# Attention score matmuls regrouped into eight half-height head pairs, with a new bank completion order for the row maxima and exponentials

A Trainium2 kernel in raw Bass, reviewed for correctness before it was run.

## The reference

~~~python
import numpy as np
import jax
import jax.numpy as jnp
def _softmax(x, axis=-1):
    return jax.nn.softmax(x, axis=axis)
def _gelu(x):
    return jax.nn.gelu(x, approximate=True)
def _silu(x):
    return jax.nn.silu(x)
def _sigmoid(x):
    return jax.nn.sigmoid(x)
def _layernorm(x, axis=-1, eps=1e-05):
    m = jnp.mean(x, axis=axis, keepdims=True)
    v = jnp.var(x, axis=axis, keepdims=True)
    return (x - m) / jnp.sqrt(v + eps)
def _scatter_add(tgt, idx, src, axis=0):
    return tgt.at[idx].add(src)
def _segment_sum(src, seg, n):
    return jax.ops.segment_sum(src, seg, n)
kernel_name = 'mk_xattn_ffn_d1_seqx_r2_861f9f'
def setup_inputs(seed: int=0):
    np.random.seed(seed)
    _w = jnp.asarray
    def _rec_inputs():
        import jax
        import jax.numpy as jnp
        _rk = jax.random.key(seed)
        x = 7.22e-05 + 1 * jax.random.normal(jax.random.fold_in(_rk, 1), (2, 2048, 512), jnp.float32)
        _lenS = 2048 - jax.random.randint(jax.random.fold_in(_rk, 7), (2,), 0, max(1, 2048 // 4) + 1, jnp.int32)
        _lenS2 = 77 - jax.random.randint(jax.random.fold_in(_rk, 8), (2,), 0, max(1, 77 // 4) + 1, jnp.int32)
        _ctx_1024P = jax.random.normal(jax.random.fold_in(_rk, 11), (2, 16, 512), jnp.float32)
        _ctx_1024c = jax.random.dirichlet(jax.random.fold_in(_rk, 511), 0.3 * jnp.ones((16,), jnp.float32), (2, 77))
        _ctx_1024t = jnp.einsum('bsk,bkd->bsd', _ctx_1024c, _ctx_1024P)
        _ctx_1024t = _ctx_1024t * jax.lax.rsqrt(jnp.mean(jnp.square(_ctx_1024t)) + 1e-12) * 0.953939
        ctx_1024 = 4.13588e-05 + 0.999923 * (_ctx_1024t + 0.3 * jax.random.normal(jax.random.fold_in(_rk, 611), (2, 77, 512), jnp.float32))
        return (x, ctx_1024)
    x, ctx_1024 = _rec_inputs()
    def _L0_xattn_setup():
        import jax, jax.numpy as jnp
        import numpy as np
        EMBED_DIM = 512
        NUM_HEADS = 16
        HEAD_DIM = EMBED_DIM // NUM_HEADS
        key = jax.random.key(seed)
        ks = jax.random.split(key, 11)
        s = 1.0 / np.sqrt(EMBED_DIM)
        inp = {'query': jax.random.normal(ks[0], (4, 1024, EMBED_DIM), jnp.float32), 'key': jax.random.normal(ks[1], (4, 1024, EMBED_DIM), jnp.float32), 'value': jax.random.normal(ks[2], (4, 1024, EMBED_DIM), jnp.float32), 'Wq': jax.random.uniform(ks[3], (EMBED_DIM, EMBED_DIM), jnp.float32, -s, s), 'bq': jax.random.uniform(ks[4], (EMBED_DIM,), jnp.float32, -s, s), 'Wk': jax.random.uniform(ks[5], (EMBED_DIM, EMBED_DIM), jnp.float32, -s, s), 'bk': jax.random.uniform(ks[6], (EMBED_DIM,), jnp.float32, -s, s), 'Wv': jax.random.uniform(ks[7], (EMBED_DIM, EMBED_DIM), jnp.float32, -s, s), 'bv': jax.random.uniform(ks[8], (EMBED_DIM,), jnp.float32, -s, s), 'Wo': jax.random.uniform(ks[9], (EMBED_DIM, EMBED_DIM), jnp.float32, -s, s), 'bo': jax.random.uniform(ks[10], (EMBED_DIM,), jnp.float32, -s, s)}
        return inp
    _L0_xattn_all = _L0_xattn_setup()
    _L0_xattn_in = {k: v for k, v in _L0_xattn_all.items() if k in ('Wq', 'bq', 'Wk', 'bk', 'Wv', 'bv', 'Wo', 'bo')}
    del _L0_xattn_all
    def _L0_ffn_setup():
        import jax, jax.numpy as jnp
        import numpy as np
        BLOCK = 16
        _GRID = jnp.array([0.0, 0.5, 1.0, 1.5, 2.0, 3.0, 4.0, 6.0], dtype=jnp.float32)
        _MID = jnp.array([0.25, 0.75, 1.25, 1.75, 2.5, 3.5, 5.0], dtype=jnp.float32)
        def fp4_quant_dequant(x):
            shape = x.shape
            xb = x.reshape(shape[:-1] + (shape[-1] // BLOCK, BLOCK))
            scale = jnp.max(jnp.abs(xb), axis=-1, keepdims=True) / 6.0
            scale = jnp.maximum(scale, jnp.float32(1e-12))
            xn = xb / scale
            idx = jnp.searchsorted(_MID, jnp.abs(xn))
            q = _GRID[idx] * jnp.sign(xn) * scale
            return q.reshape(shape)
        def fp4_linear(x, w):
            xq = fp4_quant_dequant(x)
            wq = fp4_quant_dequant(w)
            return jnp.einsum('bsk,nk->bsn', xq, wq)
        key = jax.random.key(seed)
        k1, k2, k3, k4 = jax.random.split(key, 4)
        H, I = (512, 1408)
        x = jax.random.normal(k1, (4, 2048, H), dtype=jnp.float32)
        w_gate = jax.random.normal(k2, (I, H), dtype=jnp.float32) * 0.02
        w_up = jax.random.normal(k3, (I, H), dtype=jnp.float32) * 0.02
        w_down = jax.random.normal(k4, (H, I), dtype=jnp.float32) * 0.02
        return {'x': x, 'w_gate': w_gate, 'w_up': w_up, 'w_down': w_down}
    _L0_ffn_all = _L0_ffn_setup()
    _L0_ffn_in = {k: v for k, v in _L0_ffn_all.items() if k in ('w_gate', 'w_up', 'w_down')}
    del _L0_ffn_all
    return {'x': x, 'ctx_1024': ctx_1024, 'L0_xattn_Wq': _L0_xattn_in['Wq'], 'L0_xattn_bq': _L0_xattn_in['bq'], 'L0_xattn_Wk': _L0_xattn_in['Wk'], 'L0_xattn_bk': _L0_xattn_in['bk'], 'L0_xattn_Wv': _L0_xattn_in['Wv'], 'L0_xattn_bv': _L0_xattn_in['bv'], 'L0_xattn_Wo': _L0_xattn_in['Wo'], 'L0_xattn_bo': _L0_xattn_in['bo'], 'L0_ffn_w_gate': _L0_ffn_in['w_gate'], 'L0_ffn_w_up': _L0_ffn_in['w_up'], 'L0_ffn_w_down': _L0_ffn_in['w_down']}
def reference(x, ctx_1024, L0_xattn_Wq, L0_xattn_bq, L0_xattn_Wk, L0_xattn_bk, L0_xattn_Wv, L0_xattn_bv, L0_xattn_Wo, L0_xattn_bo, L0_ffn_w_gate, L0_ffn_w_up, L0_ffn_w_down):
    import jax
    import jax.numpy as jnp
    def _L0_xattn_ref(query, key, value, Wq, bq, Wk, bk, Wv, bv, Wo, bo):
        import jax, jax.numpy as jnp
        import numpy as np
        EMBED_DIM = 512
        NUM_HEADS = 16
        HEAD_DIM = EMBED_DIM // NUM_HEADS
        B, T, E = query.shape
        S = key.shape[1]
        H, D = (NUM_HEADS, HEAD_DIM)
        q = (query @ Wq.T + bq).reshape(B, T, H, D).transpose(0, 2, 1, 3)
        k = (key @ Wk.T + bk).reshape(B, S, H, D).transpose(0, 2, 1, 3)
        v = (value @ Wv.T + bv).reshape(B, S, H, D).transpose(0, 2, 1, 3)
        scores = jnp.einsum('bhtd,bhsd->bhts', q, k) / np.sqrt(D)
        causal = jnp.triu(jnp.full((T, S), -jnp.inf, jnp.float32), k=1)
        scores = scores + causal[None, None]
        attn = jax.nn.softmax(scores, axis=-1)
        out = jnp.einsum('bhts,bhsd->bhtd', attn, v)
        out = out.transpose(0, 2, 1, 3).reshape(B, T, E)
        out = out @ Wo.T + bo
        return out
    def _L0_ffn_ref(x, w_gate, w_up, w_down):
        import jax, jax.numpy as jnp
        import numpy as np
        BLOCK = 16
        _GRID = jnp.array([0.0, 0.5, 1.0, 1.5, 2.0, 3.0, 4.0, 6.0], dtype=jnp.float32)
        _MID = jnp.array([0.25, 0.75, 1.25, 1.75, 2.5, 3.5, 5.0], dtype=jnp.float32)
        def fp4_quant_dequant(x):
            shape = x.shape
            xb = x.reshape(shape[:-1] + (shape[-1] // BLOCK, BLOCK))
            scale = jnp.max(jnp.abs(xb), axis=-1, keepdims=True) / 6.0
            scale = jnp.maximum(scale, jnp.float32(1e-12))
            xn = xb / scale
            idx = jnp.searchsorted(_MID, jnp.abs(xn))
            q = _GRID[idx] * jnp.sign(xn) * scale
            return q.reshape(shape)
        def fp4_linear(x, w):
            xq = fp4_quant_dequant(x)
            wq = fp4_quant_dequant(w)
            return jnp.einsum('bsk,nk->bsn', xq, wq)
        gate = fp4_linear(x, w_gate)
        y = fp4_linear(x, w_up)
        h = jax.nn.silu(gate) * y
        return fp4_linear(h, w_down)
    x = x + _L0_xattn_ref(_layernorm(x, axis=-1), ctx_1024, ctx_1024, L0_xattn_Wq, L0_xattn_bq, L0_xattn_Wk, L0_xattn_bk, L0_xattn_Wv, L0_xattn_bv, L0_xattn_Wo, L0_xattn_bo)
    x = x + _L0_ffn_ref(_layernorm(x, axis=-1), L0_ffn_w_gate, L0_ffn_w_up, L0_ffn_w_down)
    return x
_drawn_inputs = setup_inputs
def setup_inputs(seed=0):
    import zlib
    import numpy as np
    out = dict(_drawn_inputs(seed))
    spreads = {}
    factors = {'L0_xattn_bq': 39.22, 'L0_xattn_bk': 64.0, 'L0_xattn_bv': 3.344}
    for name, (base, spread) in spreads.items():
        noise = np.random.default_rng([zlib.crc32(name.encode()), seed]).standard_normal(out[name].shape)
        drawn = base * np.exp(spread * noise) if base else spread * noise
        out[name] = jnp.asarray(drawn.astype(out[name].dtype))
    for name, factor in factors.items():
        out[name] = (out[name] * factor).astype(out[name].dtype)
    return out
~~~

## The kernel before

This version passed the check below.

Parts that the change does not touch are left out, as marked.

~~~python
from collections import namedtuple
from contextlib import ExitStack
import numpy as np
import concourse.bass as bass
from concourse import mybir
F32 = mybir.dt.float32
F32R = mybir.dt.float32r
BF16 = mybir.dt.bfloat16
I16 = mybir.dt.int16
ACT = mybir.ActivationFunctionType
ALU = mybir.AluOpType
AX = mybir.AxisListType
P = 128
B, SEQ, E = 2, 2048, 512
CTX = 77
HEADS, HD = 16, 32
FF = 1408
EC = E // P
FC = FF // P
T = B * SEQ // P
TB = SEQ // P
SCALE = float(HD) ** -0.5
LN_EPS = 1e-5
MASKED = -1.0e30
S_BANKS = 3
S_HEADS = 6
PAIR = 2 * CTX
S_ORDER = [[4 * c + 2 * r + j for c in range(3) for j in range(2)] for r in range(2)] + [[12, 13, 14, 15]]
HALF_HEADS = HEADS // 2
HALF_ROWS = HALF_HEADS * CTX
PV_CHUNKS = -(-HALF_ROWS // P)
VW = HD + 1
def pv_chunk(k):
    lo, hi = k * P, min((k + 1) * P, HALF_ROWS)
    return hi - lo, lo // CTX, (hi - 1) // CTX
PLACED = sum(pv_chunk(k)[2] - pv_chunk(k)[1] + 1 for k in range(PV_CHUNKS))
PV_HEADS = max(pv_chunk(k)[2] - pv_chunk(k)[1] + 1 for k in range(PV_CHUNKS))
BLK = 16
QMAX = 6.0
TINY = 1e-12
TIES_DOWN = 1.0 - 2.0 ** -23
EXP_MASK = 0x7F80
HALF_BIT = 0x0040
ULP_SHIFT = 2.0 ** 22
ULP_FLOOR = 1.5 * ULP_SHIFT
RING = 5
GU_N = 352
GU = FF // GU_N
HQ_GROUPS = [(0, 4), (4, 8), (8, FC)]
SC = FC + EC
SB = SC * P // BLK
def valid(t):
    return not isinstance(t, int) or 0 <= t < T
def reached(value):
    return not isinstance(value, int) or value > 0
def bcast(ap, n):
    return ap.unsqueeze(2).to_broadcast([ap.shape[0], ap.shape[1], n])
def blocks(ap):
    return ap.rearrange("p (b k) -> p b k", k=BLK)
class Part:
    def __init__(self, lo=None, hi=None):
        self.cols = slice(lo, hi)
        self.blocks = slice(lo and lo // BLK, hi and hi // BLK)
ALL = Part()
class Quant:
    def __init__(self, ctx, nc, name, n):
        nb = n // BLK
        sb = lambda s, shape, dt=F32: ctx.enter_context(nc.sbuf_tensor(f"{name}_{s}", shape, dt))
        sem = lambda s: ctx.enter_context(nc.semaphore(f"{name}_{s}"))
# ... lines 70 to 76 left out
    def block_max(self, v, src, part=ALL):
        v.tensor_reduce(self.amax[:, part.blocks], blocks(src[:, part.cols]), AX.X, ALU.max,
                        apply_absolute_value=True).then_inc(self.amax_ready, 1)
    def block_scale(self, v, done, factor=1.0 / QMAX, part=ALL):
        v.wait_ge(self.amax_ready, done)
# ... lines 82 to 109 left out
    def rescale(self, v, done, out, part=ALL):
        v.wait_ge(self.grid_ready, done)
        return v.tensor_tensor(blocks(out[:, part.cols]), blocks(self.z[:, part.cols]),
                               bcast(self.scale[:, part.blocks], BLK), ALU.mult)
def split_matmuls(pe, out, pairs, rhs_slice=None):
    n = len(pairs)
    last = None
    for i, (lh, ll, rh, rl) in enumerate(pairs):
        pe.matmul(out, lh, rh, start=(i == 0), stop=False)
        pe.matmul(out, lh, rl, start=False, stop=False)
        last = pe.matmul(out, ll, rh, start=False, stop=(i == n - 1))
    return last
ROW = 2 * FF
KEPT = 3 * P
ROOM = ROW - KEPT
class Setup:
    def __init__(self, nc):
        with ExitStack() as sctx:
            def row(*tiles):
                sctx.enter_context(nc.sbuf_tensor(f"kept_{tiles[0][0]}", [P, KEPT], F32))
                made = [sctx.enter_context(nc.sbuf_tensor(name, shape, F32)) for name, shape in tiles]
                used = sum(int(np.prod(shape[1:])) for _, shape in tiles)
                sctx.enter_context(nc.sbuf_tensor(f"left_{tiles[0][0]}", [P, ROOM - used], F32))
                return made
            self.w_nat = [row((f"w_nat{i}", [P, EC, E]))[0] for i in range(4)]
            self.wkt, self.wvt = row(("wkt", [P, EC, E]))[0], row(("wvt", [P, EC, E]))[0]
            self.cin, self.ctxT = row(("cin", [CTX, B, E]), ("ctxT", [P, EC, B, CTX]))
            self.bv_all, self.bias_nat = row(("bv_all", [CTX, E]), ("bias_nat", [EC, 2, P]))
class Shared:
    def __init__(self, ctx, nc):
        sb = lambda name, shape, dt=F32: ctx.enter_context(nc.sbuf_tensor(name, shape, dt))
# ... lines 141 to 150 left out
        self.xn_ps = ctx.enter_context(nc.psum_tensor("xn_ps", [P, 512], F32))
        self.x1_stored, self.wd_stored = ctx.enter_context(nc.semaphore("x1_stored")), ctx.enter_context(nc.semaphore("wd_stored"))
GU_PIECES = 2 * FC
PIECES = GU_PIECES + FC
BY_DMA = 3
class FfnInput:
    def __init__(self, ctx, nc, k):
        sb = lambda name, shape: ctx.enter_context(nc.sbuf_tensor(name, shape, F32))
        sem = lambda name: ctx.enter_context(nc.semaphore(name))
# ... lines 160 to 214 left out
    def turned(self, t):
        return self.quant.z[:] if t == 0 else self.k.w_q[:]
    def transpose(self, pe, t):
        pe.wait_ge(self.xq_ready, t + 1)
# ... lines 219 to 232 left out
def attention(nc, keep, k, f, x, ctx_in, Wq, bq, Wk, bk, Wv, bv, Wo, bo, w_gate, w_up, w_down, x1_dram, wd_dram, ws_dram):
    with ExitStack() as ctx:
        sb = lambda name, shape, dt=F32: ctx.enter_context(nc.sbuf_tensor(name, shape, dt))
        ps = lambda name, shape: ctx.enter_context(nc.psum_tensor(name, shape, F32))
        sem = lambda name: keep.enter_context(nc.semaphore(name))
        TP = 3
        ident = k.ident
        ident16 = sb("ident16", [P, P], BF16)
        mask = sb("mask", [P, CTX], BF16)
        vext = sb("vext", [CTX, B, 2, HALF_HEADS, VW])
        wqh, wql = sb("wqh", [P, EC, E], F32R), sb("wql", [P, EC, E], F32R)
        bqc = sb("bqc", [P, EC])
        bkc = sb("bkc", [P, EC])
        bo_all = sb("bo_all", [P, E])
        kbd = sb("kbd", [P, B, EC, 4 * CTX])
        vbd = sb("vbd", [P, B, 2, PV_CHUNKS, PV_HEADS * VW])
        xin, xn, xnh, xnl, w_q, wquant, xn_ps = k.xin, k.xn, k.xnh, k.xnl, k.w_q, k.quant, k.xn_ps
# ... lines 250 to 261 left out
        with ExitStack() as sctx:
            sps = lambda name, shape, dt=F32: sctx.enter_context(nc.psum_tensor(name, shape, dt))
# ... lines 264 to 267 left out
        q = sb("q", [P, E])
        qt = sb("qt", [P, EC, P])
        nsmax = sb("nsmax", [P, HEADS])
        probs = sb("probs", [P, HEADS * CTX])
        probsT = sb("probsT", [P, 2 * PV_CHUNKS, P])
        rsum = sb("rsum", [P, HEADS])
# ... lines 274 to 278 left out
        q_ps = ps("q_ps", [P, 512])
        s_ps = ps("s_ps", [P, S_BANKS, 512])
        o_ps = ps("o_ps", [P, 2, 512])
        w_ps = ps("w_ps", [P, 512])
# ... lines 283 to 294 left out
        q_done, q_copied, qT_done, q_ready = sem("q_done"), sem("q_copied"), sem("qT_done"), sem("q_ready")
        s_done, nsmax_ready, probs_ready = (sem(n) for n in ("s_done", "nsmax_ready", "probs_ready"))
        pT_done, pT_ready = sem("pT_done"), sem("pT_ready")
        pv_done, rsum_ready, att_ready = sem("pv_done"), sem("rsum_ready"), sem("att_ready")
# ... lines 299 to 304 left out
        LAST = T + 1
        LOOPS = [(4, TB), (TB + 1, GU_PIECES - 2), (GU_PIECES, T - 2)]
# ... lines 307 to 320 left out
        def sp_part(sp):
# ... lines 322 to 330 left out
            def load_piece(n):
# ... lines 332 to 335 left out
                if n < GU_PIECES:
                    src = (w_gate, w_up)[n // FC].rearrange("(f p) d -> f p d", p=P)[n % FC]
                    dst = w_in[:, n % 2, :]
                else:
                    c = n - GU_PIECES
                    src = w_down.rearrange("(r p) f -> p r f", p=P)[:, :, c * P:(c + 1) * P]
# ... lines 342 to 355 left out
            def scales_in(n):
                sp.wait_ge(w_rows_stored, 16 * (n - BY_DMA + 1))
                if n > BY_DMA:
                    sp.wait_ge(wq_ready, n)
                sp.dma_start(w_wide[:], ws_dram.rearrange("b c k -> b (c k)").unsqueeze(1).to_broadcast(
                    [P // BLK, BLK, EC * P])).then_inc(w_wide_loaded, 16)
            def grid_transposed(n):
# ... lines 363 to 371 left out
            sp.dma_start(cin[:], ctx_in.rearrange("b s d -> s b d")).then_inc(in_loaded, 16)
            for i, row in enumerate((bq, bk)):
                sp.dma_start(bias_nat[:, i, :], row.rearrange("(c p) -> c p", p=P)).then_inc(in_loaded, 16)
            load(0)
# ... lines 376 to 378 left out
            load_weight(2, Wv)
            sp.dma_start(bv_all[:], bv.rearrange("(a n) -> a n", a=1).to_broadcast(bv_all.shape)).then_inc(bv_loaded, 16)
            sp.dma_start(bo_all[:], bo.rearrange("(a n) -> a n", a=1).to_broadcast(bo_all.shape)).then_inc(rows_loaded, 16)
            load_piece(1)
            load_weight(3, Wo)
# ... lines 384 to 389 left out
            for b in range(B):
                sp.wait_ge(v_ready, b + 1)
                for c in range(PV_CHUNKS):
                    rows, h0, h1 = pv_chunk(c)
                    for h in range(h0, h1 + 1):
                        lo, hi = max(h * CTX, c * P), min((h + 1) * CTX, c * P + rows)
                        sp.dma_start(vbd[lo - c * P:hi - c * P, b, :, c, (h - h0) * VW:(h - h0 + 1) * VW],
                                     vext[lo - h * CTX:hi - h * CTX, b, :, h, :]).then_inc(v_placed[b], 16)
            for a in range(1, T + 2):
                n, t = a + 2, a - 2
# ... lines 400 to 408 left out
                if t >= 0:
                    store(t)
                    if t + RING < T:
                        load(t + RING)
                    else:
                        f.load(sp, t + RING - T, x1_t[t + RING - T])
        def pool_part(pool):
# ... lines 416 to 449 left out
            pool.memset(ident[:], 0.0).then_inc(ident_zero, 1)
            pool.memset(mask[:], 0.0).then_inc(ident_zero, 1)
            pool.wait_ge(ident_zero, 2)
            pool.affine_select(out=ident[:], in_=ident[:], compare_op=ALU.not_equal, fill=1.0, base=0,
                               pattern=[[-1, P]], channel_multiplier=1).then_inc(ident_ready, 1)
            pool.affine_select(out=mask[:], in_=mask[:], compare_op=ALU.is_ge, fill=MASKED, base=0,
                               pattern=[[-1, CTX]], channel_multiplier=1).then_inc(const_ready, 1)
            pool.memset(k.half_neg[:], -0.5).then_inc(const_ready, 1)
            pool.memset(k.eps[:], LN_EPS).then_inc(pool_consts, 1)
            pool.memset(k.minus_one[:], -1.0).then_inc(pool_consts, 1)
            pool.memset(k.over_qmax[:], 1.0 / QMAX).then_inc(pool_consts, 1)
            pool.memset(vext[:, :, :, :, HD:VW], 1.0).then_inc(const_ready, 1)
            pool.memset(kbd[:], 0.0).then_inc(zeroed, 1)
            pool.memset(vbd[:], 0.0).then_inc(zeroed, 1)
            pool.wait_ge(const_ready, 3)
# ... lines 465 to 481 left out
        def pe_part(pe, first_gate, first_up):
            def lows_of(n):
                return max(0, min(n - EC, EC)) + max(0, n - 3 * EC)
            def weight_transposed(i):
                for d in range(EC):
                    n = i * EC + d
                    pe.wait_ge(w_loaded[4 if i == 0 and d >= EC // 2 else i], 16)
                    if n >= TP:
                        pe.wait_ge(wth_ready, n - TP + 1)
# ... lines 491 to 497 left out
            def biases():
                pe.wait_ge(in_loaded, 16 * 3)
                for b in range(B):
                    for c in range(EC):
                        pe.transpose(kp[:, b, c * P:c * P + CTX], cin[:, b, c * P:(c + 1) * P], ident[0:CTX, 0:CTX])
                for i in range(2):
                    last = pe.transpose(s_ps[:, 2, 8 * i:8 * i + EC], bias_nat[:, i, :], ident[0:EC, 0:EC])
                last.then_inc(small_done, 1)
            def keys():
                pe.wait_ge(small_ready, 3)
                pe.wait_ge(wth_ready, EC)
                for c in range(EC):
                    out = kp[:, c // 2, (c % 2) * 256:(c % 2) * 256 + B * CTX]
                    for d in range(EC):
                        last = pe.matmul(out, wkt[:, d, c * P:(c + 1) * P],
# ... lines 513 to 515 left out
            def values(b):
                pe.wait_ge(wth_ready, 3 * EC)
                for d in range(EC):
                    last = pe.matmul(o_ps[0:CTX, b, :], ctxT[:, d, b, :], wvt[:, d, :], start=(d == 0), stop=(d == EC - 1))
                last.then_inc(v_done, 1)
            def project_q(a):
                pe.wait_ge(xnh_ready, a + 1)
                pe.wait_ge(xnl_ready, a + 1)
                if reached(a):
                    pe.wait_ge(q_ready, a)
                else:
                    pe.wait_ge(wth_ready, 2 * EC)
                    pe.wait_ge(wtl_ready, EC)
# ... lines 529 to 543 left out
            def transpose_scales(n):
                pe.wait_ge(wquant.scale_ready, n + 1)
                pe.wait_ge(xnl_ready, min(n, T) if isinstance(n, int) else n)
                pe.transpose(xn_ps[0:E // BLK, 0:P], wquant.scale[:], ident[:]).then_inc(w_rows_done, 1)
            def transpose_att(t):
# ... lines 549 to 552 left out
                    last = pe.transpose(w_ps[:, c * P:(c + 1) * P], att[:, c * P:(c + 1) * P], ident[:])
                last.then_inc(atT_done, 1)
            def transpose_probs(t):
                pe.wait_ge(probs_ready, S_BANKS * (t + 1))
                for i in range(2 * PV_CHUNKS):
                    half, c = divmod(i, PV_CHUNKS)
                    rows = pv_chunk(c)[0]
                    at = half * HALF_ROWS + c * P
                    last = pe.transpose(s_ps[0:rows, i // 4, (i % 4) * P:(i % 4 + 1) * P], probs[:, at:at + rows], ident[:])
                    if i % 4 == 3 or i == 2 * PV_CHUNKS - 1:
                        last.then_inc(pT_done, 1)
            def transpose_xn(t):
                pe.wait_ge(xn_ready, t + 1)
                if isinstance(t, int) and 1 <= t <= 2:
                    pe.wait_ge(wl_ready, 2 * t - 1)
                elif reached(t):
                    pe.wait_ge(w_rows_ready, t - BY_DMA + 1)
                for c in range(EC):
                    last = pe.transpose(xn_ps[:, c * P:(c + 1) * P], xn[:, c * P:(c + 1) * P], ident[:])
                last.then_inc(xnT_done, 1)
            def project_out(t):
                pe.wait_ge(ath_ready, t + 1)
                pe.wait_ge(atl_ready, t + 1)
                split_matmuls(pe, w_ps[:], [(ath[:, c, :], atl[:, c, :], woh[:, c, :], wol[:, c, :])
                                            for c in range(EC)]).then_inc(wo_done, 1)
            def scores(a):
                pe.wait_ge(q_ready, a + 1)
                if reached(a):
                    pe.wait_ge(pT_ready, S_BANKS * a)
                if not reached(a):
                    pe.wait_ge(kbd_ready, 1)
                b = a // TB
                causal = isinstance(a, int) and a % TB == 0
                def masked(out, heads):
                    if causal:
                        pe.matmul(out, ident16[:], mask[:].unsqueeze(1).to_broadcast([P, heads, CTX]), start=True, stop=False)
                for c in range(3):
                    pairs = [s_ps[:, half, c * PAIR:(c + 1) * PAIR] for half in range(2)]
                    for half in range(2):
                        masked(pairs[half], 2)
                    for half in range(2):
                        r = slice(64 * half, 64 * (half + 1))
                        last = pe.matmul(pairs[half], qt[r, c, :], kbd[r, b, c, half * PAIR:(half + 1) * PAIR],
                                         start=not causal, stop=True)
                        if c == 2:
                            last.then_inc(s_done, 1)
                masked(s_ps[:, 2, 0:4 * CTX], 4)
                pe.matmul(s_ps[:, 2, 0:4 * CTX], qt[:, 3, :], kbd[:, b, 3, :],
                          start=not causal, stop=True).then_inc(s_done, 1)
            def probs_v(t):
                pe.wait_ge(pT_ready, S_BANKS * (t + 1))
                if reached(t):
                    pe.wait_ge(att_ready, 2 * t)
                b = t // TB
                if not reached(t):
                    pe.wait_ge(v_placed[0], 16 * PLACED)
                    pe.wait_ge(wth_ready, 4 * EC)
                    pe.wait_ge(wtl_ready, 2 * EC)
                elif isinstance(t, int) and t == 1:
                    pe.wait_ge(v_placed[1], 16 * PLACED)
                for half in range(2):
                    for c in range(PV_CHUNKS):
                        rows, h0, h1 = pv_chunk(c)
                        i = half * PV_CHUNKS + c
                        last = pe.matmul(o_ps[:, half, h0 * VW:(h1 + 1) * VW], probsT[0:rows, i, :],
                                         vbd[0:rows, b, half, c, 0:(h1 - h0 + 1) * VW],
                                         start=(c == 0), stop=(c == PV_CHUNKS - 1), skip_group_check=True)
                    last.then_inc(pv_done, 1)
            def iteration(a, n, down=None):
                if valid(a):
                    project_q(a)
                if isinstance(a, int) and a == 1:
                    transpose_piece(2)
                if valid(a - 2):
                    transpose_att(a - 2)
                if valid(a - 1):
                    transpose_probs(a - 1)
                if valid(a):
                    transpose_q(a)
                if valid(a + 1):
                    transpose_xn(a + 1)
                if isinstance(a, int) and a == T:
# ... lines 635 to 668 left out
        def act_part(act):
# ... lines 670 to 679 left out
            def piece_high(n, down):
                if by_dma(n):
                    act.wait_ge(wq_ready, n + 1)
                else:
                    act.wait_ge(wT_done, n + 1)
                if down:
                    c = n - GU_PIECES
                    if isinstance(c, int) and c >= 2:
                        act.wait_ge(wd_stored, 16 * (c - 1))
                    if not isinstance(c, int):
                        act.wait_ge(wd_stored, 16 * (c - 1))
                    dst = wd_out[:, c % 2, 0, :].rearrange("p (c k) -> p c k", k=P)
                else:
                    dst = k.wguh[:, :, bass.ds(n * P, P)]
                src = w_q if by_dma(n) else xn_ps
                act.activation(dst, src[:].rearrange("p (c k) -> p c k", k=P), ACT.Copy).then_inc(wh_ready, 1)
            def scale_rows(n):
                act.wait_ge(w_rows_done, n - BY_DMA + 1)
                if not isinstance(n, int) or n > BY_DMA:
                    act.wait_ge(w_rows_stored, 16 * (n - BY_DMA))
                act.activation(w_rows[:], xn_ps[0:E // BLK, 0:P], ACT.Copy).then_inc(w_rows_ready, 1)
            def probs_copy(t):
                if reached(t):
                    act.wait_ge(pv_done, 2 * t)
                for bank in range(S_BANKS):
                    n0, n1 = 4 * bank, min(4 * bank + 4, 2 * PV_CHUNKS)
                    act.wait_ge(pT_done, S_BANKS * t + bank + 1)
                    act.activation(probsT[:, n0:n1, :].rearrange("p c k -> p (c k)"), s_ps[:, bank, 0:(n1 - n0) * P],
                                   ACT.Copy).then_inc(pT_ready, 1)
            def xn_high(t):
                act.wait_ge(xnT_done, t + 1)
                if reached(t):
                    act.wait_ge(q_done, t)
                act.activation(xnh[:].rearrange("p c k -> p (c k)"), xn_ps[:], ACT.Copy).then_inc(xnh_ready, 1)
            def exps(t):
                if reached(t):
                    act.wait_ge(pT_done, S_BANKS * t)
                for bank in range(S_BANKS):
                    act.wait_ge(nsmax_ready, S_BANKS * t + bank + 1)
                    for i, h in enumerate(S_ORDER[bank]):
                        at = bank * S_HEADS + i
                        last = act.activation(probs[:, h * CTX:(h + 1) * CTX], s_ps[:, bank, i * CTX:(i + 1) * CTX], ACT.Exp,
                                              bias=nsmax[:, at:at + 1], scale=1.0)
                    last.then_inc(probs_ready, 1)
            def iteration(a, n, down=None):
                down = n - 1 >= GU_PIECES if isinstance(n, int) else down
                if first_input(a, 0):
                    act.wait_ge(xnT_done, T)
                    f.centre(act, 0)
                if first_input(a, 1):
                    f.centre(act, 1)
                if first_input(a, 2):
                    f.centre(act, 2)
                if valid(a):
                    q_copy(a)
                if valid(a - 2):
                    att_high(a - 2)
                if valid(a - 1):
                    probs_copy(a - 1)
                if piece(n):
                    if not isinstance(n, int) or n > BY_DMA:
                        act.wait_ge(grid_t_loaded, 16 * (n - BY_DMA))
                    wquant.shift(act, n + 1)
                if first_input(a, 0):
                    act.wait_ge(grid_t_loaded, 16 * (PIECES - BY_DMA))
                if first_input(a, 0, 1, 2):
                    wquant.shift(act, PIECES + a - T + 2)
                if valid(a + 1):
                    xn_high(a + 1)
                if valid(a):
                    exps(a)
                if by_dma(n - 1):
# ... lines 752 to 766 left out
            weight_high(2)
            piece_high(0, False)
            wquant.shift(act, 2)
            xn_high(1)
            exps(0)
            piece_high(1, False)
            weight_high(3)
            wquant.shift(act, 3)
            piece_high(2, False)
            run(act, iteration, 1)
        def dve_part(dve):
            def att_low(t):
                dve.wait_ge(ath_ready, t + 1)
                if reached(t):
                    dve.wait_ge(wo_done, t)
                dve.tensor_tensor(atl[:].rearrange("p c k -> p (c k)"), w_ps[:],
                                  ath[:].rearrange("p c k -> p (c k)").bitcast(F32), ALU.subtract).then_inc(atl_ready, 1)
            def q_bias(t):
                dve.wait_ge(qT_done, t + 1)
                if reached(t):
                    dve.wait_ge(s_done, S_BANKS * t)
                dve.tensor_tensor(qt[:], q_ps[:].rearrange("p (c k) -> p c k", k=P), bcast(bqc[:], P), ALU.add).then_inc(q_ready, 1)
            def xn_low(t):
                dve.wait_ge(xnh_ready, t + 1)
                dve.tensor_tensor(xnl[:].rearrange("p c k -> p (c k)"), xn_ps[:],
                                  xnh[:].rearrange("p c k -> p (c k)").bitcast(F32), ALU.subtract).then_inc(xnl_ready, 1)
            def residual(t):
                dve.wait_ge(wo_done, t + 1)
                dve.wait_ge(xb_ready, t + 1)
                if reached(t - 1):
                    dve.wait_ge(x1_stored, 16 * (t - 1))
                dve.tensor_tensor(x1[:, t % 2, :], w_ps[:], xin[:, t % RING, :], ALU.add).then_inc(x1_ready, 1)
            def score_max(t):
                if reached(t):
                    dve.wait_ge(probs_ready, S_BANKS * t)
                for bank in range(S_BANKS):
                    h0, h1 = bank * S_HEADS, min((bank + 1) * S_HEADS, HEADS)
                    dve.wait_ge(s_done, S_BANKS * t + bank + 1)
                    dve.tensor_reduce(nsmax[:, h0:h1],
                                      s_ps[:, bank, 0:(h1 - h0) * CTX].rearrange("p (h s) -> p h s", s=CTX),
                                      AX.X, ALU.max, negate=True).then_inc(nsmax_ready, 1)
            def normalise_att(t):
                if reached(t):
                    dve.wait_ge(atT_done, t)
                for half in range(2):
                    heads = slice(half * HALF_HEADS, (half + 1) * HALF_HEADS)
                    o = o_ps[:, half, 0:HALF_HEADS * VW].rearrange("p (h w) -> p h w", w=VW)
                    dve.wait_ge(pv_done, 2 * t + half + 1)
                    dve.reciprocal(rsum[:, heads].unsqueeze(2), o[:, :, HD:VW]).then_inc(rsum_ready, 1)
                    dve.wait_ge(rsum_ready, 2 * t + half + 1)
                    dve.tensor_tensor(att[:, half * 256:(half + 1) * 256].rearrange("p (h d) -> p h d", d=HD),
                                      o[:, :, 0:HD], bcast(rsum[:, heads], HD), ALU.mult).then_inc(att_ready, 1)
            def norm_stats(t):
                dve.wait_ge(x_loaded, 16 * (t + 1))
                dve.bn_stats(stats[:], xin[:, t % RING, :]).then_inc(stats_ready, 1)
                dve.wait_ge(stats_ready, 1)
                dve.wait_ge(stats_ready, t + 1)
                dve.bn_aggr(mv[:], stats[:]).then_inc(mv_ready, 1)
            def norm_apply(t):
                dve.wait_ge(rstd_ready, t + 1)
                if reached(t):
                    dve.wait_ge(xnT_done, t)
                dve.tensor_scalar(xn[:], xin[:, t % RING, :], mv[:, 0:1], rstd[:, 0:1],
                                  ALU.subtract, ALU.mult).then_inc(xn_ready, 1)
            def piece_low(n, down):
                dve.wait_ge(wh_ready, n + 1)
                if down:
                    c = n - GU_PIECES
                    high, low = (wd_out[:, c % 2, i, :].rearrange("p (c k) -> p c k", k=P) for i in range(2))
                else:
                    high, low = (w[:, :, bass.ds(n * P, P)] for w in (k.wguh, k.wgul))
                src = w_q if by_dma(n) else xn_ps
                dve.tensor_tensor(low, src[:].rearrange("p (c k) -> p c k", k=P), high.bitcast(F32),
                                  ALU.subtract).then_inc(wl_ready, 1)
# ... lines 841 to 844 left out
            def iteration(a, n, down=None):
                down = n - 2 >= GU_PIECES if isinstance(n, int) else down
                w = w_in[:, n % 2, :]
                u = a - T + 1
# ... lines 849 to 902 left out
            def biases():
                dve.wait_ge(small_done, 1)
                dve.tensor_copy(ctxT[:].rearrange("p c b s -> p b c s"),
                                kp[:].rearrange("p b (c s) -> p b c s", s=P)[:, :, :, 0:CTX]).then_inc(small_ready, 1)
                dve.tensor_copy(bqc[:], s_ps[:, 2, 0:EC]).then_inc(small_ready, 1)
                dve.tensor_scalar(bkc[:], s_ps[:, 2, 8:8 + EC], SCALE, None, ALU.mult).then_inc(small_ready, 1)
            def keys():
                dve.wait_ge(k_done, 1)
                dve.wait_ge(zeroed, 1)
                dve.wait_ge(small_ready, 3)
                for b in range(B):
                    for i in range(4):
                        r = slice(i * HD, (i + 1) * HD)
                        last = dve.scalar_tensor_tensor(
                            out=kbd[r, b, :, i * CTX:(i + 1) * CTX],
                            in0=kp[r].rearrange("p a (c s) -> p (a c) s", c=2)[:, :, b * CTX:(b + 1) * CTX],
                            scalar=SCALE, in1=bcast(bkc[r, :], CTX), op0=ALU.mult, op1=ALU.add)
                last.then_inc(kbd_ready, 1)
            def values(b):
# ... lines 922 to 924 left out
                dve.tensor_tensor(vext[:, b, :, :, 0:HD].rearrange("s a h d -> s (a h) d"),
                                  o_ps[0:CTX, b, :].rearrange("s (h d) -> s h d", d=HD),
                                  bv_all[:].rearrange("s (h d) -> s h d", d=HD), ALU.add).then_inc(v_ready, 1)
            def weight_low(i):
# ... lines 929 to 945 left out
            dve.wait_ge(ident_ready, 1)
            dve.tensor_copy(ident16[:], ident[:])
            norm_stats(0)
            biases()
# ... lines 950 to 959 left out
            values(0)
            piece_low(0, False)
            piece_rounded(1)
            score_max(0)
# ... lines 964 to 967 left out
            norm_apply(2)
            piece_low(1, False)
            weight_low(3)
            piece_rounded(2)
            piece_low(2, False)
            run(dve, iteration, 1)
        over = Over(q_done, q_ready, pT_ready, att_ready, wo_done, x1_ready, xb_ready)
        return Parts(sp_part, pool_part, pe_part, act_part, dve_part), over
def feed_forward(nc, keep, k, f, over, x1_dram, wd_dram, st_dram, out):
    with ExitStack() as ctx:
        sb = lambda name, shape, dt=F32: ctx.enter_context(nc.sbuf_tensor(name, shape, dt))
        sem = lambda name: keep.enter_context(nc.semaphore(name))
# ... lines 980 to 994 left out
        ps = lambda name, shape: ctx.enter_context(nc.psum_tensor(name, shape, F32))
# ... lines 996 to 1012 left out
        NG = len(HQ_GROUPS)
        END = T - 1
        lasth, lastl = (w[:, 0, 0:FF].rearrange("p (c k) -> p c k", k=P) for w in (k.wguh, k.wgul))
        FIRST_PART, LAST_PART = Part(None, 2 * GU_N), Part(2 * GU_N, None)
# ... lines 1017 to 1020 left out
        def rounded(a):
            if not isinstance(a, int):
                return a + 2
            return {0: 3, 1: None}.get(a, a + 2 if a + 2 < T else None)
        def halves_of(t):
            if isinstance(t, int) and t == 1:
# ... lines 1027 to 1032 left out
        LOOP_FROM, LOOP_TO = 4, T - 2
        WD_PARTS = [(0, 6), (6, 9), (9, FC)]
        MID = HQ_GROUPS[1][1]
        penh, penl = (w[:, 1, 0:FF].rearrange("p (c k) -> p c k", k=P) for w in (k.wguh, k.wgul))
        def high_of(t):
            return lasth if is_end(t) else penh if is_pen(t) else hqh[:]
        def low_of(t):
            return lastl if is_end(t) else penl if is_pen(t) else hql[:]
        def sum_of(t):
            return u_ps[:, 1, :] if is_end(t) else u_ps[:, 0, :] if is_pen(t) else d_ps[:]
        def run(eng, iteration):
            for a in range(LOOP_FROM):
# ... lines 1045 to 1055 left out
        def first_gate(pe, c):
            if c == 0:
                pe.wait_ge(f.xqh_ready, 1)
                pe.wait_ge(f.xql_ready, 1)
                pe.wait_ge(over.q_taken, T)
            else:
                pe.wait_ge(over.probsT_taken, S_BANKS * T)
            cols = slice(c * GU_N, (c + 1) * GU_N)
            split_matmuls(pe, g_ps[:, c, 0:GU_N], [
                (xqh[:, d, :], xql[:, d, :], k.wguh[:, d, cols], k.wgul[:, d, cols]) for d in range(EC)
            ]).then_inc(gate_done, 1)
        def first_up(pe):
            cols = slice(FF, FF + GU_N)
            split_matmuls(pe, u_ps[:, 0, 0:GU_N], [
                (xqh[:, d, :], xql[:, d, :], k.wguh[:, d, cols], k.wgul[:, d, cols]) for d in range(EC)
            ]).then_inc(up_done, 1)
        def sp_part(sp):
# ... lines 1073 to 1088 left out
            def x_scales_in(t):
# ... lines 1090 to 1092 left out
                for b in range(P // BLK):
                    sp.dma_start(scale_wide[b * BLK:(b + 1) * BLK, FC:SC, :].rearrange("p c k -> p (c k)"),
                                 st_dram[b:b + 1, FC * P:SC * P].to_broadcast([BLK, EC * P])).then_inc(x_wide_loaded, 16)
            def scales_in(t):
                if reached(t):
                    sp.wait_ge(hqf_ready, t)
                for b in range(P // BLK):
                    sp.dma_start(scale_wide[b * BLK:(b + 1) * BLK, 0:FC, :].rearrange("p c k -> p (c k)"),
                                 st_dram[b:b + 1, 0:FC * P].to_broadcast([BLK, FC * P])).then_inc(wide_loaded, 16)
            def load_down(part):
                c0, c1 = WD_PARTS[part]
# ... lines 1104 to 1134 left out
        def pe_part(pe):
            def gate(t, c):
# ... lines 1137 to 1139 left out
                high, low = halves_of(t)
                cols = slice(c * GU_N, (c + 1) * GU_N)
                if reached(GU * t + c - 1):
                    pe.wait_ge(silu_ready, GU * t + c - 1)
# ... lines 1144 to 1146 left out
            def up(t, c):
                high, low = halves_of(t)
                cols = slice(FF + c * GU_N, FF + (c + 1) * GU_N)
                if reached(GU * t + c - 1):
                    pe.wait_ge(hid_ready, GU * t + c - 1)
# ... lines 1152 to 1162 left out
            def last_transposed(g):
                pe.wait_ge(last_ready, 1 if g == 0 else 2)
                if g < 2:
                    pe.wait_ge(rows_ready, END)
# ... lines 1167 to 1224 left out
        def act_part(act):
# ... lines 1226 to 1266 left out
            def x_high(t):
                act.wait_ge(xf_ready, t - 1)
                act.wait_ge(up_done, GU if isinstance(t, int) and t == 2 else GU * t)
                act.activation(xqh[:], xf, ACT.Copy).then_inc(f.xqh_ready, 1)
            def first_high():
# ... lines 1272 to 1445 left out
def program(nc, x, ctx_in, Wq, bq, Wk, bk, Wv, bv, Wo, bo, w_gate, w_up, w_down, out):
    x1_dram = nc.dram_tensor("x1_dram", (B * SEQ, E), F32, kind="Internal").ap()
    wd_dram = nc.dram_tensor("wd_dram", (P, 2, FC, E), F32, kind="Internal").ap()
    st_dram = nc.dram_tensor("st_dram", (P // BLK, SC * P), F32, kind="Internal").ap()
    ws_dram = nc.dram_tensor("ws_dram", (P // BLK, EC, P), F32, kind="Internal").ap()
# ... lines 1451 to 1477 left out
_INS = ['x', 'ctx_1024', 'L0_xattn_Wq', 'L0_xattn_bq', 'L0_xattn_Wk', 'L0_xattn_bk', 'L0_xattn_Wv', 'L0_xattn_bv',
        'L0_xattn_Wo', 'L0_xattn_bo', 'L0_ffn_w_gate', 'L0_ffn_w_up', 'L0_ffn_w_down']
def kernel(**inputs):
# ... lines 1481 to 1485 left out
    for name in _INS:
        a = _np.ascontiguousarray(inputs[name])
        arrays[f"in_{name}_dram"] = a
        args.append(nc.dram_tensor(f"in_{name}_dram", a.shape, mybir.dt.from_np(a.dtype), kind="ExternalInput").ap())
    args.append(nc.dram_tensor("out_0_dram", (B, SEQ, E), F32, kind="ExternalOutput").ap())
# ... lines 1491 to 1494 left out
~~~

## The change

The change computes all scores as eight K=64 matmuls, one per pair of heads. They mostly alternate between the lower and upper 64 rows of the PE array, so neighbouring matmuls can overlap, and the block-diagonal K=128 matmul for heads 12 to 15 is dropped. `S_PAIRS` fixes the issue order, keeping the two pairs that share bank 2 apart and completing bank 1 first, then bank 0, then bank 2. `S_DONE` records that order, so that `score_max` and `exps` take each bank as soon as it is complete.

~~~diff
--- before.py
+++ after.py
@@ -24,9 +24,11 @@
 MASKED = -1.0e30
 S_BANKS = 3
 S_HEADS = 6
 PAIR = 2 * CTX
+S_PAIRS = [(0, 1), (0, 0), (1, 1), (1, 0), (2, 1), (3, 0), (2, 0), (3, 1)]
 S_ORDER = [[4 * c + 2 * r + j for c in range(3) for j in range(2)] for r in range(2)] + [[12, 13, 14, 15]]
+S_DONE = [1, 0, 2]
 HALF_HEADS = HEADS // 2
 HALF_ROWS = HALF_HEADS * CTX
 PV_CHUNKS = -(-HALF_ROWS // P)
 VW = HD + 1
@@ -582,24 +584,17 @@
                 if not reached(a):
                     pe.wait_ge(kbd_ready, 1)
                 b = a // TB
                 causal = isinstance(a, int) and a % TB == 0
-                def masked(out, heads):
+                for c, half in S_PAIRS:
+                    bank, at = (half, c * PAIR) if c < 3 else (2, half * PAIR)
+                    out, r = s_ps[:, bank, at:at + PAIR], slice(64 * half, 64 * (half + 1))
                     if causal:
-                        pe.matmul(out, ident16[:], mask[:].unsqueeze(1).to_broadcast([P, heads, CTX]), start=True, stop=False)
-                for c in range(3):
-                    pairs = [s_ps[:, half, c * PAIR:(c + 1) * PAIR] for half in range(2)]
-                    for half in range(2):
-                        masked(pairs[half], 2)
-                    for half in range(2):
-                        r = slice(64 * half, 64 * (half + 1))
-                        last = pe.matmul(pairs[half], qt[r, c, :], kbd[r, b, c, half * PAIR:(half + 1) * PAIR],
-                                         start=not causal, stop=True)
-                        if c == 2:
-                            last.then_inc(s_done, 1)
-                masked(s_ps[:, 2, 0:4 * CTX], 4)
-                pe.matmul(s_ps[:, 2, 0:4 * CTX], qt[:, 3, :], kbd[:, b, 3, :],
-                          start=not causal, stop=True).then_inc(s_done, 1)
+                        pe.matmul(out, ident16[:], mask[:].unsqueeze(1).to_broadcast([P, 2, CTX]), start=True, stop=False)
+                    last = pe.matmul(out, qt[r, c, :], kbd[r, b, c, half * PAIR:(half + 1) * PAIR],
+                                     start=not causal, stop=True)
+                    if (c, half) in ((2, 1), (2, 0), (3, 1)):
+                        last.then_inc(s_done, 1)
             def probs_v(t):
                 pe.wait_ge(pT_ready, S_BANKS * (t + 1))
                 if reached(t):
                     pe.wait_ge(att_ready, 2 * t)
@@ -713,10 +708,10 @@
                 act.activation(xnh[:].rearrange("p c k -> p (c k)"), xn_ps[:], ACT.Copy).then_inc(xnh_ready, 1)
             def exps(t):
                 if reached(t):
                     act.wait_ge(pT_done, S_BANKS * t)
-                for bank in range(S_BANKS):
-                    act.wait_ge(nsmax_ready, S_BANKS * t + bank + 1)
+                for n, bank in enumerate(S_DONE):
+                    act.wait_ge(nsmax_ready, S_BANKS * t + n + 1)
                     for i, h in enumerate(S_ORDER[bank]):
                         at = bank * S_HEADS + i
                         last = act.activation(probs[:, h * CTX:(h + 1) * CTX], s_ps[:, bank, i * CTX:(i + 1) * CTX], ACT.Exp,
                                               bias=nsmax[:, at:at + 1], scale=1.0)
@@ -798,11 +793,11 @@
                 dve.tensor_tensor(x1[:, t % 2, :], w_ps[:], xin[:, t % RING, :], ALU.add).then_inc(x1_ready, 1)
             def score_max(t):
                 if reached(t):
                     dve.wait_ge(probs_ready, S_BANKS * t)
-                for bank in range(S_BANKS):
+                for i, bank in enumerate(S_DONE):
                     h0, h1 = bank * S_HEADS, min((bank + 1) * S_HEADS, HEADS)
-                    dve.wait_ge(s_done, S_BANKS * t + bank + 1)
+                    dve.wait_ge(s_done, S_BANKS * t + i + 1)
                     dve.tensor_reduce(nsmax[:, h0:h1],
                                       s_ps[:, bank, 0:(h1 - h0) * CTX].rearrange("p (h s) -> p h s", s=CTX),
                                       AX.X, ALU.max, negate=True).then_inc(nsmax_ready, 1)
             def normalise_att(t):
~~~

## The check

The check is the build for the chip, then a run in the instruction-level simulator with its race detector on. The run must end, and the outputs must be finite and agree with the reference within bounds. The ways it can end:

A. it passes
B. a data race: two accesses to the same memory (SBUF, PSUM or DRAM) that nothing orders, a PSUM bank conflict among them
C. a semaphore race: a wait that different increments can meet, or an increment or clear that is not ordered with a wait and can change what the wait sees
D. deadlock or hang: instructions wait on each other for ever, whether the build finds the cycle, the simulator stops, or the run times out
E. NaN or inf turns up in an output or on the way
F. wrong values: finite, but they differ from the reference by more than the check allows
G. a read of memory that was never written or still holds another tile's data, or an access out of bounds
H. the build refuses the kernel: no space, an operand or instruction that the hardware rules do not allow, or a check of the builder such as low-precision accumulation
I. the chip stops the program with an error

## The review, before the run

**Bank order against semaphore counts.** `s_done` rises on (2,1), (2,0) and (3,1).
- Bank 1 holds (0,1), (1,1), (2,1), so it is complete at the first increment.
- Bank 0 holds (0,0), (1,0), (2,0), so it is complete at the second.
- Bank 2 holds (3,0) and (3,1), so it is complete at the third.

`S_DONE = [1, 0, 2]` matches. `score_max` waits `S_BANKS * t + i + 1` and reduces `S_DONE[i]`. `exps` waits the same count on `nsmax_ready` in the same order. Each trip still gives three increments of `s_done`, `nsmax_ready` and `probs_ready`, so waits on multiples of `S_BANKS` keep their meaning: `q_bias`, `transpose_probs` and the opening wait of `score_max`. None of the visible waits outside these loops uses a partial count tied to score bank order. `pT_done` and `pT_ready` are counted per bank, but their order is unchanged.

**Cross-engine bank use inside a trip.** While DVE reduces bank 1, PE writes banks 2 and 0. While DVE reduces bank 0, PE writes only bank 2 and ACT reads bank 1. When DVE reads bank 2, PE has finished its scores and ACT reads bank 1 or 0. ACT enters a bank only after that bank's `nsmax_ready`. No two engines meet in one bank.

**Two row tiles in bank 2.** This place deserves the least trust. (3,0) uses rows 0–63 and (3,1) uses rows 64–127, and both write bank 2. The Trainium skill's PSUM page says that different row tiles must not write one bank at the same time. The issue order is (2,1), (3,0), (2,0), (3,1). (2,0) needs the same rows as (3,0), so it streams after it, and (3,1) issues after (2,0). The two bank-2 writes are therefore separated by a matmul of equal length, 154 columns. Every other neighbouring pair on different rows targets different banks. The skill's TensorE page also has matmuls start and end in program order. A strict checker that counted drain time could still object, but that is remote.

For the DVE read of bank 2, (3,0) precedes (2,0), whose increment DVE has already waited for. That read is ordered even without relying on completion order across row tiles.

**Accumulation groups.** In the causal trips (a = 0 and 16), each mask matmul opens a group with `start=True`, and the K=64 matmul closes it immediately. No second group opens in that bank in between. In other trips each pair is a complete group. (3,1)'s start clears written-bits in bank 2 but not (3,0)'s data, and nothing accumulates there later. Banks 0 and 1 already relied on this.

**Layout.** `keys` puts head i's rows at `i * HD` and columns at `i * CTX`. Rows 0–63 therefore meet only columns 0–153, and rows 64–127 only columns 154–307. Splitting c = 3 drops only zero products. Bank 2 receives heads 12, 13 at column 0 and 14, 15 at 154, as `S_ORDER[2]` expects. Banks 0 and 1 keep `4c + 2r + j`. `nsmax` columns stay `bank * S_HEADS + i` on both sides. All columns read are written: 462, 462 and 308.

**Reuse.** `scores(a)` waits `pT_ready, S_BANKS * a`, so every `probs_copy` read of `s_ps` is over. `scores(0)` waits `kbd_ready`. That follows DVE's reads of `kp` and of the bias columns in `s_ps[:, 2]`, so starting in bank 1 is harmless. `qt` is overwritten only after the full `s_done` count. `probs_v(0)` waits for all weight transposes, which points to their PSUM slots lying over `o_ps` and `w_ps` rather than the score banks.

**Build.** Half-height operands at partition 64 and the index `kbd[r, b, c, ...]` were already in use. The `kbd` accesses go from seven to eight. The two-head mask broadcast has 154 columns, as the output does.

**Numerics.** The products are the same, and only zero terms leave the contraction. The FP4 rounding downstream is sensitive to tiny changes, but none is expected of any size.

Chances: A 0.85, B 0.06, C 0.02, D 0.01, E 0.01, F 0.02, G 0.01, H 0.015, I 0.005.

Forecast: A

## The result

The version failed with a data race.

~~~text
PsumBankConflict: PSUM bank conflict (core 0): PE WRITE(s_ps) and the earlier PE WRITE(s_ps) both use PSUM bank 4, partitions 0-31, and nothing orders them: the earlier instruction is PE instruction #114 and engine PE is only synchronized with PE instructions through #94. PSUM collision: two Tensor Engine matmuls from different row tiles (stationary operands at SBUF partitions 0 and 64, tiling mode 64x128) write the same PSUM bank quadrant (partitions 0-127 and 0-127) without ordering. The PE array runs different row tiles of one tiling mode concurrently; on trn2 this is NRT error 1004 (PSUM_COLLISION) at 4 or more fp32 columns per matmul and silently wrong sums at 1-2 columns. Order the two with a semaphore wait, or put them on different banks. (neuron-cc's scheduler fences such pairs, in a pass concourse does not run; Tile serializes the accesses to each PSUM bank.)
Prior Instruction I-2242 :  PE Matmult out=[dt.float32@s_ps_set+1024:[[1536, 128], [1, 154]]] in=[dt.float32@kbd_set+924:[[2464, 64], [1, 154]], dt.float32@qt_set+384:[[512, 64], [1, 128]]] start_tensor_calc=False stop_tensor_calc=True tile_size=(64, 128) tile_position=(0, 0) 
Current Instruction I-2246 :  PE Matmult out=[dt.float32@s_ps_set+1178:[[1536, 128], [1, 154]]] in=[dt.float32@kbd_set+158774:[[2464, 64], [1, 154]], dt.float32@qt_set+33152:[[512, 64], [1, 128]]] start_tensor_calc=False stop_tensor_calc=True tile_size=(64, 128) tile_position=(64, 0)  update:S[s_done]++1
~~~

## The repair

A later version passed the same check. Against the failing version:

~~~diff
--- before.py
+++ after.py
@@ -19,21 +19,20 @@
 FC = FF // P
 T = B * SEQ // P
 TB = SEQ // P
 SCALE = float(HD) ** -0.5
 LN_EPS = 1e-5
 MASKED = -1.0e30
 S_BANKS = 3
 S_HEADS = 6
 PAIR = 2 * CTX
-S_PAIRS = [(0, 1), (0, 0), (1, 1), (1, 0), (2, 1), (3, 0), (2, 0), (3, 1)]
 S_ORDER = [[4 * c + 2 * r + j for c in range(3) for j in range(2)] for r in range(2)] + [[12, 13, 14, 15]]
-S_DONE = [1, 0, 2]
+S_DONE = [2, 0, 1]
 HALF_HEADS = HEADS // 2
 HALF_ROWS = HALF_HEADS * CTX
 PV_CHUNKS = -(-HALF_ROWS // P)
 VW = HD + 1
 def pv_chunk(k):
     lo, hi = k * P, min((k + 1) * P, HALF_ROWS)
     return hi - lo, lo // CTX, (hi - 1) // CTX
 PLACED = sum(pv_chunk(k)[2] - pv_chunk(k)[1] + 1 for k in range(PV_CHUNKS))
 PV_HEADS = max(pv_chunk(k)[2] - pv_chunk(k)[1] + 1 for k in range(PV_CHUNKS))
@@ -579,27 +578,34 @@
                                             for c in range(EC)]).then_inc(wo_done, 1)
             def scores(a):
                 pe.wait_ge(q_ready, a + 1)
                 if reached(a):
                     pe.wait_ge(pT_ready, S_BANKS * a)
                 if not reached(a):
                     pe.wait_ge(kbd_ready, 1)
                 b = a // TB
                 causal = isinstance(a, int) and a % TB == 0
-                for c, half in S_PAIRS:
-                    bank, at = (half, c * PAIR) if c < 3 else (2, half * PAIR)
-                    out, r = s_ps[:, bank, at:at + PAIR], slice(64 * half, 64 * (half + 1))
+                def masked(out, heads):
                     if causal:
-                        pe.matmul(out, ident16[:], mask[:].unsqueeze(1).to_broadcast([P, 2, CTX]), start=True, stop=False)
-                    last = pe.matmul(out, qt[r, c, :], kbd[r, b, c, half * PAIR:(half + 1) * PAIR],
-                                     start=not causal, stop=True)
-                    if (c, half) in ((2, 1), (2, 0), (3, 1)):
-                        last.then_inc(s_done, 1)
+                        pe.matmul(out, ident16[:], mask[:].unsqueeze(1).to_broadcast([P, heads, CTX]), start=True, stop=False)
+                masked(s_ps[:, 2, 0:4 * CTX], 4)
+                pe.matmul(s_ps[:, 2, 0:4 * CTX], qt[:, 3, :], kbd[:, b, 3, :],
+                          start=not causal, stop=True).then_inc(s_done, 1)
+                for c in range(3):
+                    pairs = [s_ps[:, half, c * PAIR:(c + 1) * PAIR] for half in range(2)]
+                    for half in range(2):
+                        masked(pairs[half], 2)
+                    for half in range(2):
+                        r = slice(64 * half, 64 * (half + 1))
+                        last = pe.matmul(pairs[half], qt[r, c, :], kbd[r, b, c, half * PAIR:(half + 1) * PAIR],
+                                         start=not causal, stop=True)
+                        if c == 2:
+                            last.then_inc(s_done, 1)
             def probs_v(t):
                 pe.wait_ge(pT_ready, S_BANKS * (t + 1))
                 if reached(t):
                     pe.wait_ge(att_ready, 2 * t)
                 b = t // TB
                 if not reached(t):
                     pe.wait_ge(v_placed[0], 16 * PLACED)
                     pe.wait_ge(wth_ready, 4 * EC)
                     pe.wait_ge(wtl_ready, 2 * EC)
~~~

## Which parts matter

Each of these was run through the same check:

- only the part of the repair at lines 588 to 596 (from `for c, half in S_PAIRS:`) of the failing version: failed with a data race ("PsumBankConflict: PSUM bank conflict (core 0): DVE READ(s_ps) and the earlier PE WRITE(s_ps) both use PSUM bank 3, partitions 0-31, and nothing orders them: the earlier instruction is PE instruction #114 and engine DVE is only synchronized with PE instructions through #104. Two engines may not access one 2048-byte PSUM bank within the same 32-partition quadrant at the same time, reads included and whether or not their bytes overlap (here partitions 0-127 on PE and 0-127 on DVE): the bank is one single-ported RAM per partition and the hardware does not ar")

## Why

**The two writes.** Both offsets in the message decode from the code. `s_ps` is `[P, S_BANKS, 512]`, so `s_ps_set+1024` is bank 2 of `s_ps`, column 0. `s_ps_set+1178` is the same bank, column 154. In `kbd`, 924 is 3 × 308, so I-2242 is pair (3, 0) on rows 0–63. 158774 − 64 × 2464 is 1078 = 924 + 154, so I-2246 is pair (3, 1) on rows 64–127.

Both have `start_tensor_calc=False`, which happens only when `causal` holds (a = 0 or 16). The `kbd` offset has no batch term of 1232, so b = 0 and the trip is a = 0.

**The fault.** It comes from the line
`bank, at = (half, c * PAIR) if c < 3 else (2, half * PAIR)`
together with `r = slice(64 * half, 64 * (half + 1))`. For c < 3 the bank is `half`, so of the two 64-row tiles bank 0 gets only the lower and bank 1 only the upper. For c = 3 both halves go to bank 2, so two row tiles of one tiling mode write one bank.

`S_PAIRS` puts (2, 0) between them, and in this trip two mask matmuls as well (I-2243 to I-2245 fit these three). None of these is a wait. The checker reports PE synchronised with its own instructions only through #94, while (3, 0) is #114. It does not take issue order, or the matmuls in between, as ordering.

**What the repair does.** Its lines at 588 to 596 restore one K=128 matmul, `qt[:, 3, :]` against `kbd[:, b, 3, :]`, into `s_ps[:, 2, 0:4 * CTX]`. No 64-row tile writes bank 2 any more, and banks 0 and 1 keep one row tile each. This removes the cause; it does not merely hide it.

The block also moves this matmul to the front. The conflict does not need that: the version before the change issued it last, with banks taken in order 0, 1, 2, and passed. But the move changes the completion order to 2, 0, 1.

That is why the part run with only this block fails. `S_DONE` is still `[1, 0, 2]`, so DVE takes the first `s_done`, now given for bank 2, as leave to reduce bank 1. The numbers fit if scores start at #103. Then #104 is the K=128 matmul that DVE has waited for, and #114 is the c = 2 mask write into bank 1 of `s_ps`. That is PSUM bank 3, since bank 2 of `s_ps` is PSUM bank 4.

So `S_DONE = [2, 0, 1]` is needed because the block reorders; it does not touch the row-tile conflict. Deleting `S_PAIRS` only removes a name no longer used.

**Other ways (not run).** The K=128 matmul could be issued last with `S_DONE = [0, 1, 2]`, which is the earlier order. Alternatively, PE could wait on a semaphore raised by (3, 0) before issuing (3, 1). Moving (3, 1) to bank 0 or 1 does not fit: 462 + 154 columns exceeds 512.

**Not settled.** The run stopped at this conflict, so it does not show whether the rest of the failing version, its matched `S_DONE` included, would have passed.

## On a chip

The Trainium skill's PSUM page says that two TensorE writes from different row tiles of one tiling mode into one bank and quadrant raise error 1004 at 4 or more fp32 columns, and these write 154. That harm needs the two writes to overlap in time. Nothing shown settles whether they do with (2, 0) between them, plus two mask matmuls in the causal trips, so the skill supports the hazard but not a certain failure.

## The review in hindsight

The review found the exact place, called it the one that "deserves the least trust", and cited the governing rule. It then closed the suspicion with "The two bank-2 writes are therefore separated by a matmul of equal length, 154 columns" and priced a checker's objection as "remote".

The step that went wrong was to treat issue order, plus an estimate of streaming time, as ordering. The PSUM page it cited leaves synchronisation of such writes to software, and `scores` has no wait after its opening ones. Program-order start and end, which it took from the TensorE page, stand beside that page's own account of row tiles starting about 4 ns apart and running concurrently. So they do not keep two matmuls from overlapping.

The code before the change also gave the answer. There each 64-row tile had its own bank, and within `scores` bank 2 was written only by full-height matmuls. The new `bank` expression breaks that for c = 3 alone, and asking of each bank "which row tiles write it, and which wait separates them" would have shown it.

The bank-order accounting for `S_DONE` was sound. The part run shows what happens when that order does not match.

## What to carry to other kernels

When a matmul is split into row tiles, list for every PSUM bank which row tiles write it. Two row tiles of one tiling mode that write one bank and quadrant need a wait or an explicit drain between them, or separate banks; other matmuls issued in between did not count as ordering in the check above. When matmuls are reordered, the consumer's bank order must change with the order of the increments, because a count says only how many banks are done, not which.
